# A change to a kernel

A Trainium2 kernel in raw Bass. Each change is traced through the code before it is run; then its result is given, and at the end why.

## The inputs

From the reference program:

~~~python
kernel_name = 'mk_seq_preln_d2_jaxref_r8_2a11ef'
~~~

The reference program's inputs, by name, type and shape:

~~~text
L0_attn_x: float32 [1, 1024, 256]
L0_attn_Wq: float32 [256, 256]
L0_attn_bq: float32 [256]
L0_attn_Wk: float32 [256, 256]
L0_attn_bk: float32 [256]
L0_attn_Wv: float32 [256, 256]
L0_attn_bv: float32 [256]
L0_attn_Wo: float32 [256, 256]
L0_attn_bo: float32 [256]
L0_ffn_wq_gate: int32 [704, 256]
L0_ffn_s_gate: float32 [704]
L0_ffn_wq_up: int32 [704, 256]
L0_ffn_s_up: float32 [704]
L0_ffn_wq_down: int32 [256, 704]
L0_ffn_s_down: float32 [256]
L1_attn_Wq: float32 [256, 256]
L1_attn_Wk: float32 [256, 256]
L1_attn_Wv: float32 [256, 256]
L1_attn_Wo: float32 [256, 256]
L1_ffn_gate_w: float32 [256, 768]
L1_ffn_up_w: float32 [256, 768]
L1_ffn_down_w: float32 [768, 256]
L1_ffn_gate_scale: float32 [768]
L1_ffn_up_scale: float32 [768]
L1_ffn_down_scale: float32 [256]
~~~

## The kernel

This version passes the check below. Parts that the changes do not touch are left out, as marked.

~~~python
from contextlib import ExitStack
import numpy as np
import concourse.bass as bass
from concourse import mybir
P = 128
T, C = 1024, 256
NH, HD = 16, 16
HID0, HID1 = 704, 768
NT = T // P
CH = 512
NC = T // CH
CJ = C // P
G = 4
NG = NH // G
TPC = CH // P
# ... lines 16 to 21 left out
COL_S0 = COL_BV + CJ
COL_SD0 = COL_S0 + 2 * HT
COL_S1 = COL_SD0 + CJ
# ... lines 25 to 31 stand in the diff
AX_X = mybir.AxisListType.X
Q_PARTS = (0, 0, 0, 1, 1, 2)
K_PARTS = (2, 0, 1, 0, 1, 0)
QK_ROWS = len(Q_PARTS) * HD
ALIBI_ROWS = (3, 0)
MAX_ROWS = 2
X_PIECES = (slice(0, 2), slice(2, TPC), slice(TPC, NT))
TAIL_GAP = 32
K_MAX = [QK_ROWS + a for a in ALIBI_ROWS]
K_EXP = [k + MAX_ROWS for k in K_MAX]
def qk_job(n):
    return n // 2 % CJ, n // (2 * CJ), n % 2
N_QK = CJ * NC * 2
# ... lines 45 to 49 left out
FFN_C = (1, 0)
TURN_ORDER = [t for c in FFN_C for t in range(TPC * c, TPC * (c + 1))]
TURNS_BEHIND = (2, 3)
# ... lines 53 to 65 stand in the diff
        if L == 0:
            jobs.append(("bqk_cols",))
        jobs += [("xnT", L, t) for t in range(TPC)]
        jobs += [("xnT", L, t) for t in range(TPC, NT)]
        if L == 0:
            jobs.append(("cols",))
        jobs += [("v", L, t) for t in range(NT)]
        if L == 0:
            jobs += [(w, k) for w in ("gateT", "upT", "downT") for k in range(HT // 2)]
            jobs += [("w1T", m) for m in range(4)]
        gates = [("gate", L, c, ht) for c in FFN_C for ht in range(WHOLE[L])]
# ... lines 77 to 83 stand in the diff
    jobs = []
    for L in range(LAYERS):
        jobs += [("qk", L, n) for n in range(N_QK)]
        if L == 0:
            jobs.append(("bias",))
        ups = [("up", L, c, ht) for c in FFN_C for ht in range(WHOLE[L])]
# ... lines 90 to 101 stand in the diff
    return jobs
A_AT = {job: n for n, job in enumerate(ring_a_jobs())}
B_AT = {job: n for n, job in enumerate(ring_b_jobs())}
def max_items(c):
    items = []
    if c > 0:
        items += [(qt, 0, (h,), 0, CH * c) for qt in range(TPC) for h in range(G)]
    for qt in reversed(range(TPC)):
        keys = P * (qt + 1)
        per = CH // keys
        items += [(qt, 1, tuple(range(h, h + per)), CH * c, keys) for h in range(0, G, per)]
    return items
CGS = [(0, 0), (1, 0), (2, 0), (0, 1), (1, 1), (2, 1), (3, 1), (3, 0)]
N_CG = len(CGS)
M_BANKS = 3
T_LAG = 2
# ... lines 118 to 130 stand in the diff
    entries = []
    waiting = []
    for cg in range(N_CG):
        for n, it in enumerate(max_items(CGS[cg][1])):
            entries.append(("max", cg, it))
            if waiting and n == T_LAG:
                entries.append(("turn", waiting.pop()))
        waiting.append(cg)
    entries.append(("turn", waiting.pop()))
    order, done = [], 0
    def upto(n):
        nonlocal done
        while done < min(n, len(entries)):
            order.append(entries[done])
# ... lines 145 to 162 left out
    def early(s, place):
        order.extend(("early",) + job for job in E_STEPS.get((s - last, place), []))
    at = 0.0
    for s in range(len(exp_steps())):
        upto(pace(at))
        order.append(("exp", s, 0))
        early(s, 0)
        upto(pace(at + 0.25 * wide(s)))
        order.append(("exp", s, 1))
        early(s, 1)
        upto(pace(at + 0.5 * wide(s)))
        if s >= PV_LAG:
            order.append(("pv", s - PV_LAG))
        early(s, 2)
        at += wide(s)
# ... lines 178 to 184 stand in the diff
STEPS = exp_steps()
ORDER = attention_order()
N_MAX = sum(e[0] in ("max", "turn") for e in ORDER)
LAST_STEP = {cg: max(s for s, x in enumerate(STEPS) if x[0] == cg) for cg in range(N_CG)}
def step_span(s):
    cg, kt = STEPS[s]
    g, c = CGS[cg]
    return g, c, kt, max(kt * P - c * CH, 0), kt * P >= c * CH
STEEP = [h for h in range(NH) if (P - 1) * 2.0 ** (-0.5 * (h + 1)) > 80.0]
TRI = [s for s in range(len(STEPS)) if step_span(s)[4]]
TRI_AT = {s: n for n, s in enumerate(TRI)}
N_TRI = len(TRI)
def alibi_tail():
    bf16 = mybir.dt.np(BF16)
    start = 2.0 ** -0.5
    slopes = np.array([start * start ** i for i in range(NH)], np.float32)
    bias = slopes[:, None] * (np.arange(T, dtype=np.float32) - np.float32(T - 1))[None, :]
    rest = bias.astype(np.float32) / np.float32(SCALE)
    rows = []
    for _ in range(3):
# ... lines 205 to 211 stand in the diff
def two_layer_kernel(nc, a, out, tail):
    with ExitStack() as ctx:
        def sb(name, shape, dt):
            return ctx.enter_context(nc.sbuf_tensor(name, shape, dt))
        def sem(name):
            return ctx.enter_context(nc.semaphore(name))
        ps = ctx.enter_context(nc.psum_tensor("ps", [P, 8, CH], F32))
        x = sb("x", [P, NT, C], F32)
        xn = sb("xn", [P, NT, C], F32)
        xnT = sb("xnT", [P, CJ, T], F32)
        xhl = xnT[:, :, :].bitcast(FP16).rearrange("p j (s t) -> p j s t", s=2)
        parts = sb("parts", [P, 4, 3, CH], BF16)
        rest = sb("rest", [P, 2, CH], F32)
        qS = sb("qS", [P, NC, NH, CH], BF16)
        kS = sb("kS", [P, NH, T], BF16)
        v1 = sb("v1", [P, NT, NH, 2 * HD], F32)
        prob = sb("prob", [P, 3, G, CH], F32)
        oT = sb("oT", [P, NG, T], F32)
        onT = sb("onT", [P, 2, CJ, P], F32)
# ... lines 231 to 235 left out
        w0 = sb("w0", [P, 4, CJ, C], F32)
# ... lines 237 to 267 left out
        d1 = w0[:, :, :, :].rearrange("p m j i -> p (m j i)").bitcast(BF16)[:, 0:HT * C].rearrange("p (k i) -> p k i", k=HT)
        sd1 = sb("sd1", [P, C], F32)
        stats = sb("stats", [P, NT, 6], F32)
        mv = sb("mv", [P, NT, 2], F32)
        ve = sb("ve", [P, NT], F32)
        rstd = sb("rstd", [P, NT], F32)
        nhalf = sb("nhalf", [P, NT], F32)
        warm = sb("warm", [P, 1], F32)
        ident = sb("ident", [P, P], F32)
        identb = sb("identb", [P, P], BF16)
# ... lines 278 to 283 stand in the diff
        f_whole, f_rest = prob[:, :, 0], prob[:, :, 1]
        y = prob[:, :, 2, 0:C]
        sg = rest
        bqk_dims = rest[0:2 * CJ, 0, 0:P]
        x_in = [sem(f"x_in{n}") for n in range(len(X_PIECES))]
        w0_in, wvo_in = [sem(f"w0_in{m}") for m in range(2)], sem("wvo_in")
        w0_turned, bqk_turned = sem("w0_turned"), sem("bqk_turned")
        b0_in, bo_in = sem("b0_in"), sem("bo_in")
        rows_zero, rows_in = sem("rows_zero"), sem("rows_in")
        w1_in = sem("w1_in")
        ffn0_in, ffn0d_in = sem("ffn0_in"), sem("ffn0d_in")
        ffn1s_in = sem("ffn1s_in")
        w8_in = sem("w8_in")
        tail_in = sem("tail_in")
        a_full, a_free = sem("a_full"), sem("a_free")
        b_full, b_free = sem("b_full"), sem("b_free")
# ... lines 300 to 309 stand in the diff
        dve_step = sem("dve_step")
        hi_done, mid_done, lo_done = sem("hi_done"), sem("mid_done"), sem("lo_done")
        stacked = [sem(f"stacked{n}") for n in range(N_QK)]
        mneg_done, mT_done = sem("mneg_done"), sem("mT_done")
        m_stacked = [sem(f"m_stacked{k}") for k in range(2)]
        ones_k = sem("ones_k")
        ffn0_w = sem("ffn0_w")
        w8_exp, w8_round = sem("w8_exp"), sem("w8_round")
        bo_done = sem("bo_done")
        x_biased = sem("x_biased")
        f_done = sem("f_done")
        fx_hi = sem("fx_hi")
        f_hi, f_left, f_mid, f_lo = sem("f_hi"), sem("f_left"), sem("f_mid"), sem("f_lo")
        y_done = sem("y_done")
        x_final = sem("x_final")
        stored = sem("stored")
        ctx.enter_context(nc.allow_non_contiguous_dma(reason="biases and scales, a few elements per partition"))
        block = ctx.enter_context(nc.Block())
        N_STEP = len(STEPS)
# ... lines 329 to 338 stand in the diff
            return w1T[:, m]
        def hidden_span(n):
            return slice(FFN_C[n // HT] * CH, (FFN_C[n // HT] + 1) * CH)
        def by_dim(row):
            return row.rearrange("p (m h d) -> p m d h", m=CJ, d=HD)
        def dim_first(row):
            return row.rearrange("p (m d h) -> p m d h", m=CJ, d=HD)
        @block.sync
        def _(sp):
# ... lines 348 to 354 stand in the diff
                sp.dma_start(col_rows[row:row + full], s[0:full * P].rearrange("(k p) -> k p", p=P)).then_inc(rows_in, 16)
                sp.dma_start(col_rows[row + full:row + HT, 0:HID0 - full * P], s[full * P:HID0].unsqueeze(0)).then_inc(rows_in, 16)
            for row, n in ((COL_SD0, "L0_ffn_s_down"), (COL_BV, "L0_attn_bv"),
# ... lines 358 to 366 stand in the diff
                heads = slice(mt * NH // CJ, (mt + 1) * NH // CJ)
                for part, done in enumerate((hi_done, mid_done, lo_done)):
                    sp.wait_ge(done, L * N_QK + k + 1)
                    for r, stands in enumerate((Q_PARTS, K_PARTS)[w]):
                        if stands == part:
                            rows = slice(r, QK_ROWS, len(Q_PARTS))
                            dst = qS[rows, c, heads, :] if w == 0 else kS[rows, heads, c * CH:(c + 1) * CH]
                            sp.dma_start(dst, part_slots[k][:, part]).then_inc(stacked[k], 16)
            def spread_max(L, cg):
                g, c = CGS[cg]
# ... lines 377 to 383 stand in the diff
                            sp.dma_start(g0[:, m, 0:full].bitcast(I32), w[0:full * P].rearrange("(k p) i -> p k i", p=P)).then_inc(ffn0_in, 16)
                            sp.dma_start(g0[0:HID0 - full * P, m, full].bitcast(I32), w[full * P:HID0]).then_inc(ffn0_in, 16)
                    if (L, k) == (0, W1_AFTER):
# ... lines 387 to 396 stand in the diff
                    sp.wait_ge(pv_done, N_STEP)
                    sp.dma_start(k_chunks[K_MAX[1]:K_EXP[1]], tail[ALIBI_ROWS[0]:ALIBI_ROWS[0] + MAX_ROWS, :, 0:CH]).then_inc(ones_k, 16)
            yout = out.rearrange("o (t p) c -> p (o t) c", p=P)
            for n, t in enumerate(DOWN_ORDER[1]):
                sp.wait_ge(x_final, n + 1)
                sp.dma_start(yout[:, t, :], x[:, t, :]).then_inc(stored, 16)
            sp.wait_ge(stored, 16 * NT)
        @block.gpsimd
        def _(pool):
# ... lines 406 to 410 left out
            nc.gpsimd.memset(nhalf[:], -0.5)
# ... lines 412 to 417 left out
                                        pattern=[[-1, P]], channel_multiplier=1)
            nc.gpsimd.affine_select(out=mask_q[:], in_=mask_q[:], compare_op=ALU.is_ge, fill=NEG, base=0,
# ... lines 420 to 425 stand in the diff
                chain(nc.gpsimd.tensor_tensor(w[:, cols], w[:, cols], top[:, cols], ALU.subtract))
                chain(nc.gpsimd.tensor_scalar(top[:, cols], w[:, cols], 0.55 * 2.0 ** 120, 0.0, ALU.mult, ALU.mult))
# ... lines 428 to 436 left out
            def cut_triangles(L):
                for s in TRI:
# ... lines 439 to 442 left out
                    for pair in range(G // 2):
                        pool.wait_ge(s_free, 2 * n + pair + 1)
# ... lines 445 to 447 left out
            def rstd_of(n):
                for pair in range(2 * n, 2 * n + 2):
                    first = 2 * LN_PAIRS[n // 2][pair % 4]
                    tiles = slice(first, first + 2)
# ... lines 452 to 454 left out
                    nc.gpsimd.tensor_tensor(rstd[:, tiles], ve[:, tiles], nhalf[:, tiles], ALU.pow).then_inc(rstd_done, 1)
                    if n // 2 % 2 and first >= TPC:
                        pool.wait_ge(rstd_done, pair + 1)
                        for t in (first, first + 1):
                            nc.gpsimd.tensor_scalar(xn[:, t], x[:, t], mv[:, t, 0:1], rstd[:, t:t + 1],
                                                    ALU.subtract, ALU.mult).then_inc(xn_pool, 1)
# ... lines 461 to 470 stand in the diff
                for ht in range(HT):
                    r = hid_rows(0, ht)
# ... lines 473 to 481 left out
            pool.wait_ge(xn_done, NT)
            pool.wait_ge(bo_done, 1)
            for t in range(NT):
                nc.gpsimd.tensor_tensor(x[:, t], x[:, t], bo[:], ALU.add).then_inc(x_biased, 1)
            cut_triangles(0)
# ... lines 487 to 493 stand in the diff
            for n in range(2):
                if n:
# ... lines 496 to 514 left out
        def _(pe):
            def take_a(job):
                n = A_AT[job]
                if n >= 4:
                    pe.wait_ge(a_free, n - 3)
                return ps[:, n % 4]
            def take_b(job):
                n = B_AT[job]
                if n >= 4:
                    pe.wait_ge(b_free, n - 3)
                return ps[:, 4 + n % 4]
            def projection_v(L, t):
# ... lines 527 to 530 left out
                mmi.then_inc(a_full, 1)
# ... lines 532 to 541 left out
            def turn_w1(m):
# ... lines 543 to 549 left out
                mmi.then_inc(a_full, 1)
            def turn_gate_up(m, k):
# ... lines 552 to 558 left out
                mmi.then_inc(a_full, 1)
            def turn_down(k):
# ... lines 561 to 569 left out
                mmi.then_inc(a_full, 1)
# ... lines 571 to 598 left out
            def exp_scores(L, s, pair):
                g, c, kt, off, diagonal = step_span(s)
                n = 2 * (L * N_STEP + s) + pair
                if n >= 2:
                    pe.wait_ge(s_free, n - 1)
# ... lines 604 to 615 left out
            def times_v(L, s):
                g, c, kt, off, diagonal = step_span(s)
                cg = STEPS[s][0]
                n = L * N_STEP + s
                if diagonal:
                    pe.wait_ge(tri_done, 2 * (L * N_TRI + TRI_AT[s] + 1))
                else:
                    pe.wait_ge(s_free, 2 * (n + 1))
                if kt == 0 and L * N_CG + cg >= 1:
                    pe.wait_ge(o_taken, L * N_CG + cg)
                bank = ps[:, 7]
                for h in range(G):
                    mmi = nc.tensor.matmul(bank[32 * h:32 * h + 32, off:CH], v1[:, kt, g * G + h, :],
                                           prob[:, n % 3, h, off:CH], start=kt == 0, stop=s == LAST_STEP[cg])
# ... lines 630 to 636 stand in the diff
                    if entry[0] == "max":
                        _, cg, item = entry
                        g, c = CGS[cg]
                        for n in range(N_QK):
# ... lines 641 to 651 left out
                    elif entry[0] == "turn":
                        cg = entry[1]
                        pe.wait_ge(m_free, m_n - M_BANKS + 1)
                        pe.wait_ge(mneg_done, L * N_CG + cg + 1)
                        nc.tensor.transpose(ps[0:2 * G * TPC, 4 + m_n % M_BANKS, 0:P // 2].bitcast(BF16),
                                            mneg[:, cg % 2].rearrange("p s h t -> p (s h t)"), identb[:]).then_inc(m_full, 1)
                        m_n += 1
# ... lines 659 to 665 stand in the diff
                    elif entry[0] == "pv":
                        times_v(L, entry[1])
                    else:
# ... lines 669 to 673 left out
            def dim_major(bank, t):
                for j in range(CJ):
                    mmi = nc.tensor.transpose(bank[:, j * P:(j + 1) * P], xn[:, t, j * P:(j + 1) * P], ident[:])
                return mmi
            def times_wo(L, bank, t):
                for j in range(CJ):
# ... lines 680 to 686 stand in the diff
                    if t == TPC:
                        pe.wait_ge(m_free, (L + 1) * N_MAX)
                        pe.wait_ge(o_taken, (L + 1) * N_CG - 1)
                    mmi = query_major(bank, t)
                elif kind == "turn":
                    e_left(pe, L, "on", t)
                    mmi = dim_major(bank, t)
                else:
                    e_left(pe, L, "turn", t)
# ... lines 696 to 724 stand in the diff
                if L == 1:
                    pe.wait_ge(w8_round, 2)
                for c in FFN_C:
                    for ht in range(WHOLE[L]):
                        if (c, ht) == (FFN_C[0], TURNS_BEHIND[L]):
                            ln_transposes("ffnT", 2 * L + 1, FFN_C[1], L, *ring)
                        for m, (name, take, full) in enumerate((("gate", take_a, a_full), ("up", take_b, b_full))):
                            bank = take((name, L, c, ht))
                            if L == 0 and ht == 0:
                                pe.wait_ge(a_free, A_AT["ffnT", L, (c + 1) * TPC - 1] + 1)
                            if L == 1 and ht == 0:
                                pe.wait_ge(b_free, B_AT["ffnT", L, (c + 1) * TPC - 1] + 1)
# ... lines 737 to 755 left out
                for n, t in enumerate(DOWN_ORDER[L]):
# ... lines 757 to 774 left out
                    mmi.then_inc(b_full, 1)
            def turn_bqk():
                bank = take_a(("bqk_cols",))
                pe.wait_ge(bqk_turned, 1)
                nc.tensor.transpose(bank[:, 0:2 * CJ], bqk_dims, ident[0:2 * CJ, 0:2 * CJ]).then_inc(a_full, 1)
            def turn_cols():
                bank = take_a(("cols",))
                pe.wait_ge(rows_in, 16 * 8)
                nc.tensor.transpose(bank[:, 0:N_COLS], col_rows[:], ident[0:N_COLS, 0:N_COLS]).then_inc(a_full, 1)
# ... lines 784 to 787 left out
            for L in range(LAYERS):
                ln_transposes("xnT", 2 * L, 0, L, take_a, a_full)
                for n in range(N_QK):
# ... lines 791 to 794 left out
                    if (L, n) == (0, COLS_BEFORE):
                        turn_cols()
                        pe.wait_ge(wvo_in, 16 * 2)
                    mt, c, w = qk_job(n)
                    bank = take_b(("qk", L, n))
                    pe.wait_ge(a_free, A_AT["xnT", L, (c + 1) * TPC - 1] + 1)
                    for j in range(CJ):
                        mmi = nc.tensor.matmul(bank[:, :], attn_w(L, w)[:, j, mt * P:(mt + 1) * P],
                                               xnT[:, j, c * CH:(c + 1) * CH], start=j == 0, stop=j == CJ - 1)
                    mmi.then_inc(b_full, 1)
                    if L == 0 and n >= N_QK // 2:
                        side_job(L, n - N_QK // 2)
                if L == 0:
                    bank = take_b(("bias",))
                    pe.wait_ge(a_free, A_AT[("cols",)] + 1)
                    for j in range(CJ):
                        mmi = nc.tensor.matmul(bank[:, 0:C], bv[:, j:j + 1].to_broadcast([P, P]), w0[:, 3, j, :],
                                               start=j == 0, stop=j == CJ - 1)
                    mmi.then_inc(b_full, 1)
                for side in range(N_QK // 2 if L == 0 else 0, V_FIRST[L]):
# ... lines 815 to 822 stand in the diff
                out_projection(L)
                ffn(L)
        @block.scalar
        def _(act):
            for m, n in enumerate(("bq", "bk")):
                act.dma_start(bqk_rows[m * CJ:(m + 1) * CJ], a[f"L0_attn_{n}"].rearrange("(j p) -> j p", p=P)).then_inc(b0_in, 16)
            for m, n in enumerate(("Wq", "Wk")):
                act.dma_start(w0[:, m], a[f"L0_attn_{n}"].rearrange("(j p) o -> p j o", p=P)).then_inc(w0_in[m], 16)
            def bank_a(job):
                n = A_AT[job]
                act.wait_ge(a_full, n + 1)
                return ps[:, n % 4]
            def drain_transposed(job, L, tiles=range(NT)):
                for t in tiles:
                    bank = bank_a((job, L, t))
                    nc.scalar.copy(xnT[:, :, t * P:(t + 1) * P], bank[:, 0:C].rearrange("p (j t) -> p j t", j=CJ)).then_inc(a_free, 1)
            def qk_parts(L):
                def middle(m):
                    act.wait_ge(b_free, B_AT["qk", L, m] + 1)
                    nc.scalar.copy(part_slots[m][:, 1], rest[:, m % 2]).then_inc(mid_done, 1)
                for n in range(N_QK + 1):
                    if n == QK_FIRST:
                        middle(n - 1)
                        drain_transposed("xnT", L, range(TPC, NT))
                    if (L, n) == (0, COLS_BEFORE):
                        bank = bank_a(("cols",))
                        nc.scalar.copy(cols[:], bank[:, 0:N_COLS]).then_inc(a_free, 1)
                    if n < N_QK:
                        mt, _, w = qk_job(n)
                        job = B_AT["qk", L, n]
                        act.wait_ge(b_full, job + 1)
# ... lines 854 to 856 left out
                        nc.scalar.activation(part_slots[n][:, 0], ps[:, 4 + job % 4], ACT.Identity, bias=bias).then_inc(hi_done, 1)
                    if n >= 1 and n != QK_FIRST:
                        middle(n - 1)
            def turn_w0(m):
                act.wait_ge(w0_in[m], 16)
                for j in range(CJ):
                    nc.scalar.copy(dim_first(w0p[:, m, j]), by_dim(w0[:, m, j])).then_inc(w0_turned, 1)
            act.wait_ge(b0_in, 16 * 2)
            nc.scalar.copy(bqk_dims.rearrange("r (d h) -> r d h", d=HD), bqk_rows[:, :].rearrange("r (h d) -> r d h", d=HD)).then_inc(bqk_turned, 1)
            bank = bank_a(("bqk_cols",))
            nc.scalar.copy(bqk[:, :, :].rearrange("p w j -> p (w j)"), bank[:, 0:2 * CJ]).then_inc(a_free, 1)
            turn_w0(0)
            for L in range(LAYERS):
                drain_transposed("xnT", L, range(TPC))
                if L == 0:
                    turn_w0(1)
                    act.wait_ge(a_free, A_AT[("bqk_cols",)] + 1)
                qk_parts(L)
                if L == 0:
                    act.wait_ge(ones_v, 1)
                for t in range(NT):
                    bank = bank_a(("v", L, t))
                    nc.scalar.copy(v1[:, t, :, 0:HD], bank[:, 0:C].rearrange("p (h d) -> p h d", h=NH)).then_inc(a_free, 1)
                if L == 0:
                    for m, name in enumerate(("gateT", "upT")):
                        for k in range(HT // 2):
                            bank = bank_a((name, k))
                            w = hid_rows(0, 2 * k) + hid_rows(0, 2 * k + 1)
                            nc.scalar.copy(gu0T[:, m, :, 2 * k * P:2 * k * P + w],
                                           bank.rearrange("p (j o) -> p j o", j=CJ)[:, :, 0:w]).then_inc(a_free, 1)
                    for k in range(HT // 2):
                        bank = bank_a(("downT", k))
                        nc.scalar.copy(d0T[:, 2 * k:2 * k + 2].rearrange("p k o -> p (k o)"), bank).then_inc(a_free, 1)
                    for m in range(4):
                        bank = bank_a(("w1T", m))
                        if m < 2:
                            for j in range(CJ):
                                ins = nc.scalar.copy(dim_first(w1T[:, m, j]), by_dim(bank[:, j * C:(j + 1) * C]))
                            ins.then_inc(a_free, 1)
                        else:
                            nc.scalar.copy(w1T[:, m].rearrange("p j o -> p (j o)"), bank).then_inc(a_free, 1)
                nc.scalar.activation(warm[:], nhalf[:, 0:1], ACT.Exp)
                def take_o(s):
                    cg = STEPS[s][0]
                    if s == LAST_STEP[cg]:
                        if L == 1 and cg == 0:
                            act.wait_ge(w8_round, 2)
                        act.wait_ge(pv_done, L * N_STEP + s + 1)
                        g, c = CGS[cg]
                        nc.scalar.copy(oT[:, g, c * CH:(c + 1) * CH], ps[:, 7]).then_inc(o_taken, 1)
                for s in range(N_STEP):
                    off = step_span(s)[3]
                    n = L * N_STEP + s
# ... lines 910 to 914 left out
                    for pair in range(G // 2):
                        m = 2 * n + pair
                        act.wait_ge(s_full, m + 1)
                        nc.scalar.activation(prob[:, n % 3, 2 * pair:2 * pair + 2, off:CH],
                                             ps[:, 2 * (m % 2):2 * (m % 2) + 2, off:CH], ACT.Exp, scale=SCALE).then_inc(s_free, 1)
                    if s >= PV_LAG:
# ... lines 921 to 930 stand in the diff
                        drain_transposed("ffnT", L, tiles)
                        return
                    for t in tiles:
                        job = B_AT["ffnT", L, t]
                        act.wait_ge(b_full, job + 1)
                        nc.scalar.copy(xhl[:, :, 0, t * P:(t + 1) * P],
                                       ps[:, 4 + job % 4, 0:C].rearrange("p (j t) -> p j t", j=CJ)).then_inc(fx_hi, 1)
                def hidden_hi(n):
                    if n >= 0:
                        act.wait_ge(f_done, F_BASE[1] + n + 1)
                        nc.scalar.copy(f3[0][:, n % HT, hidden_span(n)], f_whole[:, n % 3]).then_inc(f_hi, 1)
                def hidden_mid(n):
# ... lines 943 to 957 stand in the diff
                    for ht in range(WHOLE[L]):
                        if (i, ht) == (0, TURNS_BEHIND[L]):
# ... lines 960 to 965 left out
                        nc.scalar.activation(sg[:, n % 2], bank, ACT.Silu, scale=scale).then_inc(a_free, 1)
# ... lines 967 to 969 left out
                if L == 0:
# ... lines 971 to 973 left out
                    nc.scalar.activation(sg[:, n % 2], bank, ACT.Silu).then_inc(a_free, 1)
# ... lines 975 to 979 left out
        def _(dve):
# ... lines 981 to 986 left out
            def bank_b(job):
                n = B_AT[job]
                dve.wait_ge(b_full, n + 1)
                return ps[:, 4 + n % 4]
            def ln_stats(t):
                chain(nc.vector.bn_stats(stats[:, t], x[:, t]))
                settle()
                ins = nc.vector.bn_aggr(mv[:, t], stats[:, t])
                if t % 2 == 1:
                    ins.then_inc(stats_done, 1)
            def ln_normalise(ln, half):
                for t in range(TPC * half, TPC * (half + 1)):
                    if t % 2 == 0:
                        dve.wait_ge(rstd_done, ln * NT // 2 + LN_PAIRS[ln].index(t // 2) + 1)
                        dve.wait_ge(stats_done, ln * NT // 2 + LN_PAIRS[ln].index(t // 2) + 1)
# ... lines 1002 to 1009 left out
            def add_to_x(job, L, t):
                bank = bank_b((job, L, t))
                ins = nc.vector.tensor_tensor(x[:, t], bank[:, 0:C], x[:, t], ALU.add)
                return ins
            def attention(L):
                m_n = L * N_MAX
                left = {}
                for entry in ORDER:
# ... lines 1018 to 1028 left out
                    elif entry[0] == "turn":
# ... lines 1030 to 1035 left out
                        nc.vector.tensor_copy(mT[:, entry[1] % 2], ps[0:2 * G * TPC, 4 + m_n % M_BANKS, 0:P // 2].bitcast(BF16)).then_inc(mT_done, 1)
# ... lines 1037 to 1060 left out
            for L in range(LAYERS):
                if L == 0:
                    ln_normalise(0, 1)
                    dve.wait_ge(a_free, A_AT[("bqk_cols",)] + 1)
                for n in range(N_QK + 1):
                    if n < N_QK:
                        mt, _, w = qk_job(n)
                        bank = bank_b(("qk", L, n))
                        dve.wait_ge(hi_done, L * N_QK + n + 1)
                        if L * N_QK + n >= 2:
                            dve.wait_ge(lo_done, L * N_QK + n - 1)
                        bias = bqk[:, w, mt:mt + 1] if L == 0 else 0.0
                        nc.vector.scalar_tensor_tensor(rest[:, n % 2], bank, bias, part_slots[n][:, 0],
                                                       ALU.add, ALU.subtract).then_inc(b_free, 1)
                    if n >= 1:
                        m = n - 1
                        dve.wait_ge(mid_done, L * N_QK + m + 1)
                        nc.vector.tensor_tensor(part_slots[m][:, 2], rest[:, m % 2], part_slots[m][:, 1], ALU.subtract).then_inc(lo_done, 1)
                if L == 0:
# ... lines 1080 to 1083 left out
                    nc.vector.engine_nop().then_inc(b_free, 1)
                attention(L)
                def divide(bank, t):
                    bank = bank.rearrange("p (h d) -> p h d", h=NH)
                    chain(nc.vector.reciprocal(rec[:, t % 2].unsqueeze(2), bank[:, :, HD:HD + 1]))
                    settle()
                    return nc.vector.tensor_tensor(xn[:, t].rearrange("p (h d) -> p h d", h=NH), bank[:, :, 0:HD],
                                                   rec[:, t % 2].unsqueeze(2).to_broadcast([P, NH, HD]), ALU.mult)
                def transposed_half(half):
                    for t in range(TPC * half, TPC * (half + 1)):
                        bank = bank_b(("ffnT", L, t))[:, 0:C].rearrange("p (j t) -> p j t", j=CJ)
                        dve.wait_ge(fx_hi, TURN_ORDER.index(t) + 1)
                        nc.vector.tensor_tensor(xhl[:, :, 1, t * P:(t + 1) * P], bank, xhl[:, :, 0, t * P:(t + 1) * P],
                                                ALU.subtract).then_inc(b_free, 1)
                def hidden_left(n):
                    if n >= 0:
                        dve.wait_ge(f_hi, n + 1)
                        if n >= 3:
                            dve.wait_ge(f_lo, n - 2)
                        nc.vector.tensor_tensor(f_rest[:, n % 3], f_whole[:, n % 3], f3[0][:, n % HT, hidden_span(n)],
# ... lines 1104 to 1112 stand in the diff
                        nc.vector.tensor_copy(onT[:, t % 2].rearrange("p j q -> p (j q)"), bank[:, 0:C]).then_inc(e_free, 1)
                    else:
# ... lines 1115 to 1128 stand in the diff
                        if L == 0 and ht == 2:
                            round_w8(i)
                        if (i, ht) == (0, 1):
# ... lines 1132 to 1135 left out
                        bank = bank_b(("up", L, c, ht))
                        dve.wait_ge(a_free, A_AT["gate", L, c, ht] + 1)
                        if L == 0:
                            ins = nc.vector.tensor_tensor(fT[:, ht, c * CH:(c + 1) * CH], bank, sg[:, n % 2], ALU.mult)
# ... lines 1140 to 1148 left out
                        nc.vector.engine_nop().then_inc(b_free, 1)
                        if L == 1:
                            hidden_left(k1 - 1)
                if L == 0:
                    n = F_BASE[1] - 1
                    bank = bank_b(("up", L, NC, WHOLE[L]))
                    dve.wait_ge(a_free, A_AT["gate", L, NC, WHOLE[L]] + 1)
                    nc.vector.tensor_tensor(fT[:, WHOLE[L], 0:CH], bank, sg[:, n % 2], ALU.mult).then_inc(f_done, 1)
                    dve.wait_ge(f_done, n + 1)
                    nc.vector.engine_nop().then_inc(b_free, 1)
                else:
                    hidden_left(NC * HT - 1)
                for n, t in enumerate(DOWN_ORDER[L]):
                    if L == 0:
                        add_to_x("down", L, t).then_inc(b_free, 1)
                        dve.wait_ge(b_free, B_AT["down", L, t] + 1)
# ... lines 1165 to 1169 left out
                    else:
# ... lines 1171 to 1174 left out
                        if n < NT - 4:
                            nc.vector.engine_nop().then_inc(b_free, 1)
# ... lines 1177 to 1180 left out
def kernel(**inputs):
# ... lines 1182 to 1190 left out
    tail = nc.dram_tensor("alibi_tail", arrays["alibi_tail"].shape, BF16, kind="ExternalInput").ap()
# ... lines 1192 to 1195 left out
~~~

## The check

Each version is built for the chip and then run in the instruction-level simulator with its race detector on. The run must end, and the outputs must be finite and agree with the reference within bounds. A version can fail by a data race, a semaphore race, a deadlock, NaN or inf, wrong values, a read of memory that it has not written, or a refusal by the build. The simulator fills memory that was never written with NaN and refuses most reads of bytes that still belong to an earlier tile. The race detector takes semaphore waits and drains, with what follows from them, as order. Queue order serves between TensorE's matmuls and transposes, except in the row-tile case below; on another engine it does not order a compute instruction's write after an earlier compute instruction's read, whatever the distance. It also counts as data races, when nothing orders them, two engines on one PSUM bank and 32-partition quadrant, reads included; two matmuls from different row tiles of one tiling mode into one bank and quadrant; and two Pool instructions in which different Q7 cores both read or both write the same 16 partitions, the cores being counted from each operand's start partition. A wait on an engine's compute instruction covers its earlier compute instructions. Most reads of SBUF or PSUM bytes last written under another tensor's name are refused, padding included.

## Change 1, to the kernel above

~~~diff
--- before.py
+++ after.py
@@ -25,7 +25,6 @@
 N_COLS = COL_S1 + 2 * HT
 ZERO_POINT = 128.0
 SCALE = float(HD) ** -0.5
-TWO_ONES = float(np.array([0x3F803F80], np.uint32).view(np.float32)[0])
 F32, BF16, FP16, I32 = mybir.dt.float32, mybir.dt.bfloat16, mybir.dt.float16, mybir.dt.int32
 ALU = mybir.AluOpType
 ACT = mybir.ActivationFunctionType
@@ -53,13 +52,15 @@
 DOWN_ORDER = ((4, 5, 0, 1, 2, 3, 6, 7), (4, 5, 6, 7, 0, 1, 2, 3))
 LN_PAIRS = ((0, 1, 2, 3), (2, 3, 0, 1), (2, 0, 1, 3), (2, 3, 0, 1))
 XN_BASE = (0, NT, NT + TPC, 2 * NT + TPC)
-E_BANK = {"on": 5, "turn": 6, "wo": 4}
+EARLY = (4, 5)
+RING = (6, 7, 0, 1, 2, 3)
 E_STEPS = {(1, 1): [("on", 4)], (2, 0): [("turn", 4)], (2, 1): [("on", 5)], (2, 2): [("wo", 4)],
-           (3, 0): [("turn", 5)], (3, 1): [("on", 6)], (3, 2): [("wo", 5), ("turn", 6)],
-           (4, 2): [("on", 7), ("wo", 6), ("turn", 7), ("wo", 7)]}
+           (3, 0): [("turn", 5)], (3, 2): [("wo", 5)]}
 E_JOBS = [job for at in sorted(E_STEPS) for job in E_STEPS[at]]
-E_ON_ACT = [("turn", 6), ("turn", 7)]
-E_ON_DVE = [job for job in E_JOBS if job not in E_ON_ACT]
+def e_bank(L, kind):
+    first = B_AT["on", L, RING[0]] % 4
+    on, turn = 4 + first, 4 + (first + 1) % 4
+    return {"on": on, "turn": turn, "wo": 15 - on - turn}[kind]
 def ring_a_jobs():
     jobs = []
     for L in range(LAYERS):
@@ -77,7 +78,7 @@
         if L == 0:
             gates.append(("gate", L, NC, WHOLE[L]))
         turns = [("ffnT", L, t) for t in TURN_ORDER] if L == 0 else []
-        jobs += [("onT", L, t) for t in range(TPC - 1)] + turns[0:TPC] + [("onT", L, TPC - 1)]
+        jobs += [("onT", L, t) for t in RING[:-1]] + turns[0:TPC] + [("onT", L, RING[-1])]
         jobs += gates[0:TURNS_BEHIND[L]] + turns[TPC:] + gates[TURNS_BEHIND[L]:]
     return jobs
 def ring_b_jobs():
@@ -90,12 +91,12 @@
         if L == 0:
             ups.append(("up", L, NC, WHOLE[L]))
         turns = [("ffnT", L, t) for t in TURN_ORDER] if L == 1 else []
-        for t in range(TPC + 2):
-            if t < TPC:
-                jobs.append(("on", L, t))
-            if t >= 2:
-                jobs.append(("wo", L, t - 2))
-            if t == TPC - 1:
+        for n in range(len(RING) + 2):
+            if n < len(RING):
+                jobs.append(("on", L, RING[n]))
+            if n >= 2:
+                jobs.append(("wo", L, RING[n - 2]))
+            if n == len(RING) - 1:
                 jobs += turns[0:TPC]
         jobs += ups[0:TURNS_BEHIND[L]] + turns[TPC:] + ups[TURNS_BEHIND[L]:]
         jobs += [("down", L, t) for t in DOWN_ORDER[L]]
@@ -118,13 +119,13 @@
 TURN_AHEAD = 5
 FIRST_HALF_AFTER = 6
 QK_FIRST = 2
-WARM = 26
+WARM = 60
 COLS_BEFORE = 4
 V_FIRST = (5, 2)
 FIRST_TURN_AHEAD = 7
 FFN0_AFTER = 2
 W1_AFTER = 4
-FIRST_MAX_BEFORE = (N_QK, 6)
+FIRST_MAX_BEFORE = 6
 PV_LAG = 1
 W8_DOWN_AT = 3
 def attention_order():
@@ -178,7 +179,6 @@
     upto(len(entries))
     for s in range(len(exp_steps()) - PV_LAG, len(exp_steps())):
         order.append(("pv", s))
-    early(len(exp_steps()), 2)
     return order
 def exp_steps():
     return [(cg, kt) for cg in range(N_CG) for kt in range(TPC * (CGS[cg][1] + 1))]
@@ -205,7 +205,7 @@
         part = rest.astype(bf16)
         rows.append(part)
         rest = rest - part.astype(np.float32)
-    rows += [np.ones((NH, T), bf16)] * MAX_ROWS
+    rows += [np.ones((NH, T), bf16)] * (MAX_ROWS + ALIBI_ROWS[0])
     apart = np.zeros((len(rows), NH * NC, CH + TAIL_GAP), bf16)
     apart[:, :, 0:CH] = np.stack(rows).reshape(len(rows), NH * NC, CH)
     return apart
@@ -278,6 +278,7 @@
         mask_q = sb("mask_q", [P, P], BF16)
         mask_k = sb("mask_k", [P, P], BF16)
         q_flat = qS[:, :, :, :].rearrange("p c h t -> p (c h t)")
+        q_chunks = q_flat.rearrange("p (n t) -> p n t", t=CH)
         k_chunks = kS[:, :, :].rearrange("p h t -> p (h t)").rearrange("p (n t) -> p n t", t=CH)
         fT = q_flat.bitcast(F32)[:, 0:HT * T].rearrange("p (k t) -> p k t", k=HT)
         f3 = [q_flat[:, n * HT * T:(n + 1) * HT * T].rearrange("p (k t) -> p k t", k=HT) for n in range(2)] + [kS[:, 0:HT]]
@@ -300,10 +301,10 @@
         s_full, s_free = sem("s_full"), sem("s_free")
         m_full, m_free = sem("m_full"), sem("m_free")
         tri_done = sem("tri_done")
-        ones_v, ones_q = sem("ones_v"), sem("ones_q")
+        ones_v = sem("ones_v")
         pv_done, o_taken = sem("pv_done"), sem("o_taken")
         consts, consts_step = sem("consts"), sem("consts_step")
-        e_full, e_free, e_turned = sem("e_full"), sem("e_free"), sem("e_turned")
+        e_full, e_free = sem("e_full"), sem("e_free")
         stats_done, rstd_done, xn_done = sem("stats_done"), sem("rstd_done"), sem("xn_done")
         xn_pool = sem("xn_pool")
         rstd_step = sem("rstd_step")
@@ -329,10 +330,7 @@
         def e_made(L, kind, t):
             return L * len(E_JOBS) + E_JOBS.index((kind, t)) + 1
         def e_left(engine, L, kind, t):
-            if (kind, t) in E_ON_ACT:
-                engine.wait_ge(e_turned, L * len(E_ON_ACT) + E_ON_ACT.index((kind, t)) + 1)
-            else:
-                engine.wait_ge(e_free, L * len(E_ON_DVE) + E_ON_DVE.index((kind, t)) + 1)
+            engine.wait_ge(e_free, e_made(L, kind, t))
         def attn_w(L, m):
             if L == 0:
                 return w0p[:, m] if m < 2 else w0[:, m]
@@ -348,7 +346,11 @@
             xin = a["L0_attn_x"].rearrange("o (t p) c -> p (o t) c", p=P)
             for piece, tiles in zip(x_in, X_PIECES):
                 sp.dma_start(x[:, tiles, :], xin[:, tiles, :]).then_inc(piece, 16)
+            for m, n in ((2, "Wv"), (3, "Wo")):
+                sp.dma_start(w0[:, m], a[f"L0_attn_{n}"].rearrange("(j p) o -> p j o", p=P)).then_inc(wvo_in, 16)
             full = HID0 // P
+            sp.dma_start(k_chunks[QK_ROWS:K_EXP[0]], tail[0:ALIBI_ROWS[0] + MAX_ROWS, :, 0:CH]).then_inc(tail_in, 16)
+            sp.dma_start(q_chunks[QK_ROWS:K_MAX[0]], tail[ALIBI_ROWS[0] + MAX_ROWS:, :, 0:CH]).then_inc(tail_in, 16)
             sp.wait_ge(rows_zero, 1)
             for m, n in enumerate(("gate", "up")):
                 s, row = a[f"L0_ffn_s_{n}"], COL_S0 + m * HT
@@ -358,9 +360,6 @@
                            (COL_S1, "L1_ffn_gate_scale"), (COL_S1 + HT, "L1_ffn_up_scale")):
                 whole = a[n].rearrange("(k p) -> k p", p=P)
                 sp.dma_start(col_rows[row:row + whole.shape[0]], whole).then_inc(rows_in, 16)
-            for m, n in ((2, "Wv"), (3, "Wo")):
-                sp.dma_start(w0[:, m], a[f"L0_attn_{n}"].rearrange("(j p) o -> p j o", p=P)).then_inc(wvo_in, 16)
-            sp.dma_start(k_chunks[QK_ROWS:K_EXP[0]], tail[:, :, 0:CH]).then_inc(tail_in, 16)
             sp.dma_start(bo[:], a["L0_attn_bo"].unsqueeze(0).to_broadcast([P, C])).then_inc(bo_in, 16)
             def spread(L, k):
                 mt, c, w = qk_job(k)
@@ -377,7 +376,7 @@
                 sp.wait_ge(mT_done, L * N_CG + cg + 1)
                 sp.dma_start(qS[K_MAX[L]:K_EXP[L], c, g * G:(g + 1) * G, :], mT[:, cg % 2, :]).then_inc(m_stacked[cg % 2], 16)
             for L in range(LAYERS):
-                for k in range(N_QK + 1):
+                for k in range(N_QK):
                     if (L, k) == (0, FFN0_AFTER):
                         for m, n in enumerate(("gate", "up")):
                             w = a[f"L0_ffn_wq_{n}"]
@@ -387,10 +386,9 @@
                         sp.dma_start(d0[:, :, :].bitcast(I32), a["L0_ffn_wq_down"].rearrange("(j p) i -> p j i", p=P)).then_inc(ffn0d_in, 16)
                         for m, n in enumerate(("Wq", "Wk", "Wv", "Wo")):
                             sp.dma_start(w1r[:, m], a[f"L1_attn_{n}"].rearrange("(j p) i -> p j i", p=P)).then_inc(w1_in, 16)
-                    if k == FIRST_MAX_BEFORE[L]:
+                    if k == FIRST_MAX_BEFORE:
                         spread_max(L, 0)
-                    if k < N_QK:
-                        spread(L, k)
+                    spread(L, k)
                 for cg in range(1, N_CG):
                     spread_max(L, cg)
                 if L == 0:
@@ -420,6 +418,7 @@
                                     pattern=[[-1, P]], channel_multiplier=1)
             nc.gpsimd.affine_select(out=mask_k[:], in_=mask_k[:], compare_op=ALU.is_ge, fill=NEG, base=0,
                                     pattern=[[1, P]], channel_multiplier=-1).then_inc(consts, 1)
+            nc.gpsimd.memset(v1[:, :, :, HD:2 * HD], 1.0).then_inc(ones_v, 1)
             def round_columns(w, top, dst, cols):
                 chain(nc.gpsimd.tensor_scalar(top[:, cols], top[:, cols], 2.0 ** -6, 1.5 * 2.0 ** 20, ALU.max, ALU.mult))
                 chain(nc.gpsimd.tensor_tensor(w[:, cols], w[:, cols], top[:, cols], ALU.add))
@@ -461,10 +460,6 @@
             rstd_of(0)
             rstd_of(1)
             pool.wait_ge(rstd_done, 4)
-            nc.gpsimd.memset(v1[:, :, :, HD:2 * HD], 1.0).then_inc(ones_v, 1)
-            pool.wait_ge(ones_v, 1)
-            nc.gpsimd.memset(q_flat[QK_ROWS:K_MAX[0]].bitcast(F32), TWO_ONES).then_inc(ones_q, 1)
-            pool.wait_ge(ones_q, 1)
             pool.wait_ge(ffn0_in, 16 * 4)
             pool.wait_ge(a_free, A_AT[("cols",)] + 1)
             for m in range(2):
@@ -487,7 +482,7 @@
             rstd_of(2)
             rstd_of(3)
             pool.wait_ge(ffn1s_in, 16)
-            pool.wait_ge(b_full, B_AT["wo", 0, TPC - 1] + 1)
+            pool.wait_ge(b_full, B_AT["wo", 0, RING[-1]] + 1)
             w8_src = [a["L1_ffn_gate_w"].rearrange("(j p) i -> p j i", p=P),
                       a["L1_ffn_up_w"].rearrange("(j p) i -> p j i", p=P),
                       a["L1_ffn_down_w"].rearrange("(k p) i -> p k i", p=P)]
@@ -630,7 +625,7 @@
                 mmi.then_inc(pv_done, 1)
             def attention(L):
                 m_n = L * N_MAX
-                pe.wait_ge(b_free, B_AT["on", L, 0])
+                pe.wait_ge(b_free, B_AT["on", L, RING[0]])
                 side = V_FIRST[L]
                 ready = set()
                 for n_entry, entry in enumerate(ORDER):
@@ -659,7 +654,7 @@
                     elif entry[0] == "exp":
                         cg, kt = STEPS[entry[1]]
                         if entry[1:] == (0, 0):
-                            pe.wait_ge(a_free, A_AT["onT", L, 0])
+                            pe.wait_ge(a_free, A_AT["onT", L, RING[0]])
                         if kt == 0 and entry[2] == 0:
                             pe.wait_ge(m_stacked[cg % 2], 16 * (L * N_CG // 2 + cg // 2 + 1))
                         exp_scores(L, entry[1], entry[2])
@@ -680,7 +675,7 @@
                     mmi = nc.tensor.matmul(bank[:, 0:C], onT[:, t % 2, j], attn_w(L, 3)[:, j, :], start=j == 0, stop=j == CJ - 1)
                 return mmi
             def early_job(L, kind, t):
-                bank = ps[:, E_BANK[kind]]
+                bank = ps[:, e_bank(L, kind)]
                 if t > TPC:
                     e_left(pe, L, kind, t - 1)
                 if kind == "on":
@@ -696,29 +691,36 @@
                     mmi = times_wo(L, bank, t)
                 mmi.then_inc(e_full, 1)
             def behind_early(L, job):
-                for kind, bank in E_BANK.items():
-                    if bank == 4 + B_AT[job] % 4:
-                        e_left(pe, L, kind, NT - 1)
+                for kind in ("on", "turn", "wo"):
+                    if e_bank(L, kind) == 4 + B_AT[job] % 4:
+                        e_left(pe, L, kind, EARLY[-1])
+                if B_AT[job] % 4 == 3:
+                    pe.wait_ge(o_taken, (L + 1) * N_CG)
             def out_projection(L):
-                pe.wait_ge(o_taken, (L + 1) * N_CG)
-                pe.wait_ge(s_free, 2 * (L + 1) * N_STEP)
-                for t in range(TPC + 2):
-                    if t < TPC:
+                for n in range(len(RING) + 2):
+                    if n < len(RING):
+                        t = RING[n]
                         bank = take_b(("on", L, t))
-                        if t < 3:
+                        if n < 3:
                             behind_early(L, ("on", L, t))
+                        if t == 0:
+                            pe.wait_ge(o_taken, (L + 1) * N_CG)
                         query_major(bank, t).then_inc(b_full, 1)
-                    if 1 <= t <= TPC:
-                        bank = take_a(("onT", L, t - 1))
-                        pe.wait_ge(b_free, B_AT["on", L, t - 1] + 1)
-                        dim_major(bank, t - 1).then_inc(a_full, 1)
-                    if t >= 2:
-                        bank = take_b(("wo", L, t - 2))
-                        if t == 2:
-                            behind_early(L, ("wo", L, 0))
-                        pe.wait_ge(a_free, A_AT["onT", L, t - 2] + 1)
-                        times_wo(L, bank, t - 2).then_inc(b_full, 1)
-                    if t == TPC - 1:
+                    if 1 <= n <= len(RING):
+                        t = RING[n - 1]
+                        bank = take_a(("onT", L, t))
+                        if n == 1:
+                            pe.wait_ge(s_free, 2 * (L + 1) * N_STEP)
+                        pe.wait_ge(b_free, B_AT["on", L, t] + 1)
+                        dim_major(bank, t).then_inc(a_full, 1)
+                    if n >= 2:
+                        t = RING[n - 2]
+                        bank = take_b(("wo", L, t))
+                        if n == 2:
+                            behind_early(L, ("wo", L, t))
+                        pe.wait_ge(a_free, A_AT["onT", L, t] + 1)
+                        times_wo(L, bank, t).then_inc(b_full, 1)
+                    if n == len(RING) - 1:
                         ln_transposes("ffnT", 2 * L + 1, FFN_C[0], L, *((take_a, a_full) if L == 0 else (take_b, b_full)))
             def ffn(L):
                 ring = (take_a, a_full) if L == 0 else (take_b, b_full)
@@ -815,8 +817,7 @@
                     side_job(L, side)
                 if L == 0:
                     pe.wait_ge(ones_v, 1)
-                    pe.wait_ge(tail_in, 16)
-                    pe.wait_ge(ones_q, 1)
+                    pe.wait_ge(tail_in, 16 * 2)
                 else:
                     pe.wait_ge(ones_k, 16)
                 attention(L)
@@ -921,10 +922,6 @@
                         take_o(s - PV_LAG)
                 for s in range(N_STEP - PV_LAG, N_STEP):
                     take_o(s)
-                for kind, t in E_ON_ACT:
-                    act.wait_ge(e_full, e_made(L, kind, t))
-                    nc.scalar.copy(onT[:, t % 2].rearrange("p j q -> p (j q)"), ps[:, E_BANK[kind], 0:C]).then_inc(e_turned, 1)
-                nc.scalar.activation(warm[:], nhalf[:, 0:1], ACT.Silu)
                 def transposed_half(half):
                     tiles = range(TPC * half, TPC * (half + 1))
                     if L == 0:
@@ -943,15 +940,17 @@
                     if n >= 0:
                         act.wait_ge(f_left, n + 1)
                         nc.scalar.copy(f3[1][:, n % HT, hidden_span(n)], f_rest[:, n % 3]).then_inc(f_mid, 1)
-                for t in range(TPC):
-                    if t == TPC - 1:
+                for n, t in enumerate(RING):
+                    if n == len(RING) - 1:
                         transposed_half(FFN_C[0])
                     bank = bank_a(("onT", L, t))
-                    if t >= 2:
-                        act.wait_ge(b_full, B_AT["wo", L, t - 2] + 1)
+                    if n >= 2:
+                        act.wait_ge(b_full, B_AT["wo", L, RING[n - 2]] + 1)
                     else:
-                        act.wait_ge(e_full, e_made(L, "wo", NT - 2 + t))
+                        act.wait_ge(e_full, e_made(L, "wo", EARLY[n]))
                     nc.scalar.copy(onT[:, t % 2].rearrange("p j q -> p (j q)"), bank[:, 0:C]).then_inc(a_free, 1)
+                    if n == 0:
+                        nc.scalar.activation(warm[:], nhalf[:, 0:1], ACT.Silu)
                 if L == 1:
                     act.wait_ge(ffn1s_in, 16)
                 for i, c in enumerate(FFN_C):
@@ -1104,9 +1103,9 @@
                                                 ALU.subtract).then_inc(f_left, 1)
                 if L == 0:
                     dve.wait_ge(x_biased, NT)
-                for kind, t in E_ON_DVE:
+                for kind, t in E_JOBS:
                     dve.wait_ge(e_full, e_made(L, kind, t))
-                    bank = ps[:, E_BANK[kind]]
+                    bank = ps[:, e_bank(L, kind)]
                     if kind == "on":
                         divide(bank, t).then_inc(e_free, 1)
                     elif kind == "turn":
@@ -1115,14 +1114,15 @@
                         nc.vector.tensor_tensor(x[:, t], bank[:, 0:C], x[:, t], ALU.add).then_inc(e_free, 1)
                         e_left(dve, L, kind, t)
                         ln_stats(t)
-                for t in range(TPC + 2):
-                    if t < TPC:
-                        divide(bank_b(("on", L, t)), t).then_inc(b_free, 1)
-                    if t >= 2:
-                        add_to_x("wo", L, t - 2).then_inc(b_free, 1)
-                        dve.wait_ge(b_free, B_AT["wo", L, t - 2] + 1)
-                        ln_stats(t - 2)
-                    if L == 1 and t == TPC - 1:
+                for n in range(len(RING) + 2):
+                    if n < len(RING):
+                        divide(bank_b(("on", L, RING[n])), RING[n]).then_inc(b_free, 1)
+                    if n >= 2:
+                        t = RING[n - 2]
+                        add_to_x("wo", L, t).then_inc(b_free, 1)
+                        dve.wait_ge(b_free, B_AT["wo", L, t] + 1)
+                        ln_stats(t)
+                    if L == 1 and n == len(RING) - 1:
                         transposed_half(FFN_C[0])
                 for i, c in enumerate(FFN_C):
                     for ht in range(WHOLE[L]):
~~~

### Trace

1. The hunks, in order.
 - `TWO_ONES` is removed. `E_BANK`, `E_ON_ACT` and `E_ON_DVE` are replaced by `EARLY`, `RING` and `e_bank`, which touches banks 4-6. `E_STEPS` keeps tiles 4 and 5 only.
 - `ring_a_jobs` and `ring_b_jobs` follow `RING` (6,7,0,1,2,3), so A and B ring indices move.
 - `WARM` becomes 60 and `FIRST_MAX_BEFORE` becomes 6 for both layers. The trailing `early(...)` is removed.
 - `alibi_tail` has three more rows of ones. There is a new view `q_chunks`. `ones_q` and `e_turned` are removed.
 - SP: Wv/Wo load earlier, two tail DMAs increment `tail_in`, and `spread_max(L, 0)` comes before k = 6 in layer 0 as well.
 - Pool: the v1 memset moves earlier and the q memset is removed.
 - PE, ACT, DVE: the early jobs all drain on DVE, and `out_projection` has six tiles. Its `o_taken` and `s_free` waits move, and the Silu warm-up moves.

2. Tail. Rows are now 3 + (2 + 3) = 8. `k_chunks[96:101]` takes `tail[0:5]`, and `q_chunks[96:99]` takes `tail[5:8]`, which are ones. q is 2·16·512 = 16384 elements, viewed as 32 chunks of 512, matching `[3, 32, 512]`. Layer 1 takes `tail[3:5]`, still ones. Are rows 96-98 of q written under qS before the first read? The DMA writes them, and PE waits `tail_in, 16 * 2`, the full count of both DMAs, before `attention(0)`. The Trainium skill says only the full sum shows that DMAs sharing a semaphore have landed; 32 is that sum. The spread DMAs write rows 0-95 and the max rows are 99-100, so they are disjoint.

3. Pool memset. `v1[:, :, :, HD:2 * HD]` carries `ones_v`. ACT's v copies and PE both still wait for it. Pool itself lost `wait_ge(ones_v, 1)`, which stood before the q memset at partition 96; that memset is gone, and the Pool instructions printed after it touch ve, rstd, xn and weights rather than v1. No printed wait on `ones_q` or `e_turned` remains.

4. SP order in layer 0. At k = 6 SP waits `mT_done >= 1` before `spread(0, 6)` and `spread(0, 7)`. Can cg 0's turn need jobs 6 or 7? `qk_job`: n = 0,1 give (mt 0, c 0), 2,3 (mt 1, c 0), 4,5 (mt 0, c 1), 6,7 (mt 1, c 1). cg 0 is (g 0, c 0) and cg 1 is (g 1, c 0); both use heads 0-7 of chunk 0, so jobs 0 and 1. The turn of cg 0 comes with the third max item of cg 1. Both `w1_in` (k = 4) and `ffn0_in` (k = 2) DMAs precede the wait, so side jobs are not starved. DVE reaches attention after its own qk loop, which waits on `hi_done`, `mid_done` and `lo_done`, not on stacks. Lines 641-651, which wait for stacks, and 854-856 are left out. Layer 1 already ran in this order with the same slots. No cycle appears in the printed lines.

5. `e_bank`: `"wo": 15 - on - turn` is right only when on and turn lie in {4,5,6}. What is `B_AT["on", L, 6] % 4`? Layer 0: 8 qk + bias are 0-8, so on 6 is 9, and 9 % 4 = 1. That gives on 5, turn 6, wo 4. Layer 0 then has 12 on/wo jobs (9-20), ups 2·5 + 1 = 11 (21-31; `WHOLE[0]` = 5 follows from 704 = 5·128 + 64), and downs 32-39. Layer 1 qk is 40-47 and on 6 is 48, residue 0: on 4, turn 5, wo 6. Neither layer touches bank 7 or leaves 4-6. Before the first early job PE waits `m_free` for all max entries, which share these banks.

6. Early jobs. Sorted: on4, turn4, on5, wo4, turn5, wo5. `e_free` rises once for each on DVE, so `e_made` is the correct count, 1-6 then 7-12. turn waits for on, wo for turn, and tile 5 for tile 4 of its kind. DVE drains in the same order. The key (3, 2) is within the step loop even if `last` is 44 (s = 47), so dropping the trailing call loses none.

7. Ring onto early banks. Layer 0: on6 = 9 bank 5, on7 = 10 bank 6, on0 = 11 bank 7, wo6 = 12 bank 4. The three `on` calls to `behind_early` wait on-5, turn-5, then `o_taken` 8 for residue 3; the wo call waits wo-5. Layer 1: banks 4, 5, 6, 7; on0 waits wo-5, wo6 waits `o_taken` 16. A collision of PE with ACT's last read of bank 7 is therefore closed. Later reuse, for example on1 = 13 in bank 5, waits `b_free >= 10`, meaning on6 is freed.

8. Does on6 read oT too early, now that the general `o_taken` wait is gone? Tiles 6 and 7 lie in chunk 1; cg 7 is (3, 0). The early on4 already waited (L+1)·8 − 1, covering cgs 0-6. Tile 0 is behind `if t == 0: pe.wait_ge(o_taken, (L + 1) * N_CG)`, and tiles 1-3 follow it.

9. A banks 0-3 held scores. The first onT is at n = 1 after `pe.wait_ge(s_free, 2 * (L + 1) * N_STEP)`, so ACT's exps have finished reading.

10. Issue order against job lists. PE at n = 5: on3, onT2, wo1, then ffnT 4-7; n = 6: onT3, wo2. A list: onT 6,7,0,1,2, turns, onT 3. B list in layer 1: on3 = 56, wo1 = 57, ffnT 58-61, wo2 = 62. Both match. ACT runs `transposed_half` at n = 5 before onT 3, DVE at n = 5 after wo1. ffnT7 = 61 needs `b_free >= 58`, wo1 drained; its onT copy is ACT's n = 3, before the half. wo2 needs 59, ffnT4 drained, which waits `fx_hi` that ACT has given. No deadlock.

11. onT parity. 6,7,0,1,2,3 alternates. n = 0 waits `e_made(wo, 4)`, n = 1 `e_made(wo, 5)`, later ones wo of RING[n − 2], of equal parity: the previous readers. DVE's earlier write is ordered through PE's wait on turn.

12. rec parity on DVE: on0 rewrites `rec[:, 0]` read by on6. Queue order would not serve, but PE waits `b_free` of on6 before transposing 6 at n = 1, then issues on0 at n = 2, and DVE waits on0's `b_full`. on6 after on4 is covered by `e_left(dve, L, "wo", 4)`.

13. Statistics come in the order 4,5 | 6,7 | 0,1 | 2,3, matching `LN_PAIRS` (2,3,0,1) for both post-attention norms. Pool's writes of xn 6 and 7 come after their statistics, hence after wo and the PE transposes. Pool's weight wait, `B_AT["wo", 0, RING[-1]]`, names wo 3, the last `wo` job of the ring.

14. The `warm` write with Silu follows ACT waits on PE work that itself waited for exps issued after the Exp warm-up. The early Wv/Wo DMA has no earlier writer of those slices. The warm-up matmuls behind `WARM` are left out.

15. Weighing: no printed line gives a fault. The riskiest new access is the ring's use of bank 7 and the early banks; `behind_early` with the residue-3 `o_taken` wait closes it in both layers. Remaining doubt lies in the unseen stack waits around SP's earlier block in layer 0. The forecast is a pass.

Verdict before the run: it passes the check (chance of passing: 83 in 100).

### Result

The version passed the check. It also gave the right result on a Trainium2 chip.

## Why change 1 passed

A near version deadlocked:

~~~text
DeadlockException: Deadlock detected!
simulate(): machine quiescent with 41 timeline(s) still parked — deadlock:
  core 0 I-133: parked on SemWait { wait: SyncWait { sync_type: semaphore, id: 152, ant_name: Some("mT_done"), wait_mode: sem_ge_imm, wait_value: Some(1), wait_reg: None }, receive_overhead_ns: 0 }
  core 0 I-344: parked on SemWait { wait: SyncWait { sync_type: semaphore, id: 123, ant_name: Some("s_free"), wait_mode: sem_ge_imm, wait_value: Some(1), wait_reg: None }, receive_overhead_ns: 35 }
[cut]
~~~

From that version to this one:

~~~diff
--- before.py
+++ after.py
@@ -626,5 +626,5 @@
             def attention(L):
                 m_n = L * N_MAX
-                pe.wait_ge(b_free, B_AT["on", L, 0])
+                pe.wait_ge(b_free, B_AT["on", L, RING[0]])
                 side = V_FIRST[L]
                 ready = set()
@@ -655,5 +655,5 @@
                         cg, kt = STEPS[entry[1]]
                         if entry[1:] == (0, 0):
-                            pe.wait_ge(a_free, A_AT["onT", L, 0])
+                            pe.wait_ge(a_free, A_AT["onT", L, RING[0]])
                         if kt == 0 and entry[2] == 0:
                             pe.wait_ge(m_stacked[cg % 2], 16 * (L * N_CG // 2 + cg // 2 + 1))
~~~

The easiest place to break is in PE's `attention(L)`, where two waits, one at its opening and one before the first exp, hand the banks of the two rings over to the scores. In layer 0 the B ring has 8 qk jobs and the bias, indices 0-8, so draining them takes `b_free` to 9. `RING` begins with 6, so `B_AT["on", 0, 6]` is 9, and `pe.wait_ge(b_free, B_AT["on", L, RING[0]])` asks only for jobs already drained.

The near version kept tile 0, now third in the ring: on 6, 7, 0 are 9, 10, 11. Its wait for 11 needs on 6 and on 7 freed, but PE issues those in `out_projection`, after `attention`. PE would thus stop before the first max.

The message fits. `mT_done` 1 is likely SP in `spread_max(0, 0)`, and `s_free` 1 likely Pool in `cut_triangles`; both would be downstream of PE, whose own line is likely among those cut.

`pe.wait_ge(a_free, A_AT["onT", L, RING[0]])` keeps the same rule on the A ring: onT 0 stands two places after onT 6, so the old index would ask for two copies not yet possible. With only that line stale: not run. The rule, that such a wait must name the first ring job after attention, comes from the code.

The trace in hindsight. The forecast was right, but no step tested the two waits that the near version had stale, of which the first is enough to hang it. Step 5 derived on 6 = 9, the number that decides it, and used it only for banks; step 10 checked deadlock only in the output ring.

Step 3 is false in "touch ve, rstd, xn and weights rather than v1": printed Pool code also updates `x[:, t]` with `bo`. That v1 is not touched holds for the printed lines.

Step 1 goes through PE without naming either changed wait in `attention`.

Step 4 rested partly on the left-out stack waits, step 6 on a guessed `last`, and step 5 inferred `WHOLE[0]` = 5. The pass settles the doubt about SP's earlier block in layer 0 for this version.

To carry over. When a change reorders the jobs of a ring, recheck every wait that uses a job's ring index as a count of jobs drained so far, and confirm that each job below that index is issued before the wait.
